# A change to a kernel

A Trainium2 kernel in raw Bass. Each change is traced through the code before it is run; then its result is given, and at the end why.

## The inputs

From the reference program:

~~~python
kernel_name = 'mk_adj_resnorm_d4_adj_r2_b6daa0'
~~~

The reference program's inputs, by name, type and shape:

~~~text
x: float32 [32, 256, 384]
adj: bool [32, 256, 256]
L0_gnn_W: float32 [12, 384, 32]
L0_gnn_b: float32 [32]
L0_gnn_w_src: float32 [12, 32, 1]
L0_gnn_w_dst: float32 [12, 32, 1]
L0_gnn_H_w: float32 [384, 384]
L0_gnn_H_b: float32 [384]
L1_gnn_Wq: float32 [384, 384]
L1_gnn_bq: float32 [384]
L1_gnn_Wk: float32 [384, 384]
L1_gnn_bk: float32 [384]
L1_gnn_Wv: float32 [384, 384]
L1_gnn_bv: float32 [384]
L1_gnn_Wf: float32 [384, 384]
L1_gnn_bf: float32 [384]
L2_gnn_Wq: float32 [384, 384]
L2_gnn_bq: float32 [384]
L2_gnn_Wk: float32 [384, 384]
L2_gnn_bk: float32 [384]
L2_gnn_Wv: float32 [384, 384]
L2_gnn_bv: float32 [384]
L2_gnn_Wf: float32 [384, 384]
L2_gnn_bf: float32 [384]
L3_gnn_Wq: float32 [384, 384]
L3_gnn_bq: float32 [384]
L3_gnn_Wk: float32 [384, 384]
L3_gnn_bk: float32 [384]
L3_gnn_Wv: float32 [384, 384]
L3_gnn_bv: float32 [384]
L3_gnn_Wf: float32 [384, 384]
L3_gnn_bf: float32 [384]
~~~

## The kernel

This version passes the check below. Parts that the changes do not touch are left out, as marked.

~~~python
import concourse.bass as bass
from concourse import mybir
from contextlib import ExitStack
F32 = mybir.dt.float32
F32R = mybir.dt.float32r
BF16 = mybir.dt.bfloat16
U8 = mybir.dt.uint8
ALU = mybir.AluOpType
ACT = mybir.ActivationFunctionType
P = 128
B, N, D = 32, 256, 384
NT = N // P
DC = D // P
# ... lines 14 to 16 left out
HEADS, HEAD_DIM = 6, 64
# ... lines 18 to 21 left out
START = 4
def at(per_unit, half, u, n):
    return half * (2 * per_unit) + (u * per_unit + n + START)
def start(eng, *sems):
    for s in sems:
        eng.sem_inc(s, START)
def f32(ap):
    return ap.bitcast(F32)
def every_slot(eng, first, slot):
    last = first + (HALVES - 1)
# ... lines 32 to 34 left out
        half = first + pair
# ... lines 36 to 42 left out
def held(eng, sem, value, passed):
    eng.wait_ge(sem, value)
# ... lines 45 to 49 left out
def gat_phase(nc, x, adj, y, w, w_sd, b_row, hb_rows, ident_dram, sel_dram, fold_dram):
    STEPS = 9
    GROUPS = GAT_HEADS // 2
    with ExitStack() as ctx:
        def sb(name, shape, dt=F32):
            return ctx.enter_context(nc.sbuf_tensor("g_" + name, shape, dt))
        def sem(name):
            return ctx.enter_context(nc.semaphore("g_" + name))
        x_sb = [sb(f"x{p}", [P, NT, D]) for p in range(2)]
# ... lines 59 to 89 left out
        residual = [sb(f"residual{p}", [P, NT, D]) for p in range(2)]
# ... lines 91 to 98 left out
        cx_ps = [ctx.enter_context(nc.psum_tensor(f"g_cx{i}", [P, 512], F32)) for i in range(2)]
        pj_ps = [ctx.enter_context(nc.psum_tensor(f"g_pj{i}", [P, 512], F32)) for i in range(2)]
        passed = sem("passed")
        x_loaded = [sem(f"x_loaded{p}") for p in range(2)]
        stored = [sem(f"stored{p}") for p in range(2)]
        consts_loaded = sem("consts_loaded")
        consts_ready, zeros_ready, half_ready = sem("consts_ready"), sem("zeros_ready"), sem("half_ready")
        w_hi_done, w_split, hb_ready = sem("w_hi_done"), sem("w_split"), sem("hb_ready")
        mask_ready, x_share, x_used = sem("mask_ready"), sem("x_share"), sem("x_used")
        pj_made = sem("pj_made")
        pj_hi = sem("pj_hi")
        hi_copied = sem("hi_copied")
        pj_read = sem("pj_read")
        back_made, back_read = sem("back_made"), sem("back_read")
        scores, lrelu, maxed = sem("scores"), sem("lrelu"), sem("maxed")
        exped, inverted = sem("exped"), sem("inverted")
        transposed, pt_hi_done, pt_split = sem("transposed"), sem("pt_hi_done"), sem("pt_split")
        contexts, ctx_read, ctx_bias, ctx_min, ctx_exp, elu_done = (
            sem("contexts"), sem("ctx_read"), sem("ctx_bias"), sem("ctx_min"), sem("ctx_exp"), sem("elu_done"))
        gate_done = sem("gate_done")
        gated, summed, bn, aggr = sem("gated"), sem("summed"), sem("bn"), sem("aggr")
        var_eps, rstd_done, ln_done = sem("var_eps"), sem("rstd_done"), sem("ln_done")
        X, H, TT, G, SD, LAST = 0, 2, 4, 6, 7, 8
        ALL = tuple(range(DC))
        PE_PLAN = {0: [(X, ALL)], 1: [], 2: [(X + 1, ALL)], 3: [(H, (0, 1))], 4: [(H, (2,))], 5: [(H + 1, (0, 1))], 6: [(H + 1, (2,))],
                   7: [(TT, ALL)], 8: [(TT + 1, ALL), (G, (0,))], 9: [(G, (1, 2))], 10: [(SD, ALL)], 11: [(LAST, ALL)]}
        PLAN = {j: k for j, made in PE_PLAN.items() for k, chunks in made if DC - 1 in chunks}
        BACK_PLAN = {4: 0, 5: 1}
        BANK = {X: 0, X + 1: 1, H: 0, H + 1: 0, TT: 1, TT + 1: 0, G: 1, SD: 0, LAST: 1}
        HI_STEPS = {H: 1, H + 1: 2, SD: 3}
# ... lines 129 to 131 left out
        def step(half, u, k):
            return at(STEPS, half, u, k)
# ... lines 134 to 140 left out
        def _(sp):
            def load(half, u):
                s = half * 2 + u
                sp.dma_start(x_sb[u][:, :, :], x[bass.ds(s, 1), :, :].rearrange("o (t p) d -> p (o t) d", p=P)).then_inc(x_loaded[u], 16)
                sp.dma_start(adj_sb[u][:, :, :], adj[bass.ds(s, 1), :, :].rearrange("o (t p) d -> p (o t) d", p=P)).then_inc(x_loaded[u], 16)
            def store(half, u):
                held(sp, ln_done, at(NT, half, u, NT), passed)
                sp.dma_start(y[bass.ds(half * 2 + u, 1), :, :].rearrange("o (t p) d -> p (o t) d", p=P), out_sb[u][:, :, :]).then_inc(stored[u], 16)
            start(sp, *stored)
            load(0, 0)
            for tile, source in ((ident, ident_dram), (sel, sel_dram), (fold, fold_dram), (w_stage, w), (sd_stage, w_sd), (hb_stage, hb_rows)):
                sp.dma_start(tile[:], source).then_inc(consts_loaded, 16)
            sp.dma_start(b_sb[:, :], b_row.partition_broadcast(P)).then_inc(consts_loaded, 16)
# ... lines 154 to 168 left out
            for u in range(2):
                sp.wait_ge(stored[u], 16 * HALVES + START)
        @block.gpsimd
        def _(pool):
# ... lines 173 to 176 left out
            def make_mask(half, u, prev):
                if prev:
                    pool.wait_ge(scores, at(GAT_HEADS, *prev, GAT_HEADS))
                held(pool, x_loaded[u], half * 32 + 32, passed)
                pool.tensor_scalar(mask[u][:, :, :], adj_sb[u][:, :, :], -1.0, -MASKED_GAT, ALU.add, ALU.mult).then_inc(mask_ready, 1)
            def inverse_std(half, u, eps):
                held(pool, aggr, at(NT, half, u, NT), passed)
                pool.tensor_scalar(var[:, :], mv[:, :, 1], eps, None, ALU.add).then_inc(var_eps, 1)
# ... lines 185 to 191 left out
            def total(half, u):
                held(pool, gated, at(1, half, u, 1), passed)
                pool.tensor_tensor(mix[:, :, :], mix[:, :, :], residual[u][:, :, :], ALU.add).then_inc(summed, 1)
            def share_of_x(half, u):
                pool.wait_ge(summed, at(1, half, u, -1))
                held(pool, gate_done, at(NT, half, u, NT), passed)
                pool.tensor_scalar(residual[u][:, :, :], gate[u][:, :, :], -1.0, 3.0, ALU.mult, ALU.add).then_inc(x_share, 1)
                pool.wait_ge(x_share, at(1, half, u, 1))
                pool.tensor_tensor(residual[u][:, :, :], residual[u][:, :, :], x_sb[u][:, :, :], ALU.mult).then_inc(x_used, 1)
            def layer_norm(half, u):
                pool.wait_ge(stored[u], half * 16 + START)
                held(pool, rstd_done, at(1, half, u, 1), passed)
                for t in range(NT):
                    pool.tensor_scalar(out_sb[u][:, t, :], mix[:, t, :], mv[:, t, 0:1], rstd[:, t:t + 1], ALU.subtract, ALU.mult).then_inc(ln_done, 1)
# ... lines 206 to 225 left out
        def _(act):
            start(act, pj_hi, lrelu, exped, pt_hi_done, ctx_read, ctx_exp, gate_done)
            act.wait_ge(consts_loaded, 7 * 16)
            for m in range(2):
                act.activation(w_hi[:, m], w_stage[:, m], ACT.Identity).then_inc(w_hi_done, 1)
            act.activation(sd_hi[:, :, :], sd_stage[:, :, :], ACT.Identity).then_inc(w_hi_done, 1)
            act.activation(hb_hi[:, :], hb_stage[:, :], ACT.Identity).then_inc(w_hi_done, 1)
            act.wait_ge(w_hi_done, 4)
            act.activation(hb[0:32, :], hb_hi[0:32, :], ACT.Identity)
            act.activation(ones[:, :], hb_stage[:, 0:P], ACT.Identity, scale=0.0, bias=1.0).then_inc(hb_ready, 1)
            act.wait_ge(zeros_ready, 2)
            def hi_of_step(half, u, k, prev):
                ps = pj_bank(k)
                act.wait_ge(pj_made, step(half, u, k) + 1)
                if k == SD:
                    act.activation(sd[u][:, :], ps[:, 0:N], ACT.Identity).then_inc(pj_hi, 1)
# ... lines 242 to 249 left out
                last.then_inc(pj_hi, 1)
            def gate_tanh(half, u, k):
# ... lines 252 to 254 left out
                act.wait_ge(pj_made, step(half, u, k) + 1)
                act.activation(gate[u][:, t, :], pj_bank(k)[:, 0:D], ACT.Tanh, scale=0.5).then_inc(gate_done, 1)
            def slot(cur, nxt, prev):
                for j in range(GAT_HEADS):
                    if cur:
                        act.wait_ge(scores, at(GAT_HEADS, *cur, j + 1))
                        act.wait_ge(exped, at(GAT_HEADS, *cur, j - 2))
                        act.activation(v_sb[:, j % 3], z_ps[j % 2][:, :, :], ACT.Relu, scale=-0.8).then_inc(lrelu, 1)
                    if head := behind(cur, prev, GAT_HEADS, j, 1):
                        half, u, h = head
                        act.wait_ge(maxed, at(GAT_HEADS, half, u, h + 1))
                        act.wait_ge(transposed, at(GAT_HEADS, half, u, h - 3))
                        for t in range(NT):
                            last = act.activation(exps[:, h % 4, t, :], v_sb[:, h % 3, t, :], ACT.Exp, scale=-1.0,
                                                  bias=nmax[:, u, h, t:t + 1], accum_out=sums[:, u, h, t:t + 1])
                        last.then_inc(exped, 1)
                    if nxt and PLAN.get(j) in HI_STEPS:
                        hi_of_step(*nxt, PLAN[j], prev)
                    if head := behind(cur, prev, GAT_HEADS, j, T_LAG):
# ... lines 274 to 276 left out
                        act.activation(pt_hi[:, h % 3], pt_ps[h % 2][:, :, :], ACT.Identity).then_inc(pt_hi_done, 1)
                    head = behind(cur, prev, GAT_HEADS, j, C_LAG)
                    if head and head[2] % 2 == 1:
# ... lines 280 to 282 left out
                        act.activation(ct[u][:, c, :], cx_ps[c % 2][:, 0:N], ACT.Identity).then_inc(ctx_read, 1)
# ... lines 284 to 286 left out
                    if nxt and PLAN.get(j) in (G, LAST):
                        gate_tanh(*nxt, PLAN[j])
            every_slot(act, 0, slot)
        @block.vector
        def _(dve):
            start(dve, pj_read, hi_copied, back_read, maxed, inverted, pt_split, ctx_min, elu_done, gated, bn, aggr)
# ... lines 293 to 295 left out
            dve.tensor_copy(sel_src[:, :, :], sel[:, 1, :].unsqueeze(2).to_broadcast([P, GAT_HEADS, N])).then_inc(consts_ready, 1)
            for m in range(2):
                dve.wait_ge(w_hi_done, m + 1)
                dve.tensor_tensor(w_lo[:, m], w_stage[:, m], f32(w_hi[:, m]), ALU.subtract).then_inc(w_split, 1)
            dve.wait_ge(w_hi_done, 3)
            dve.tensor_tensor(sd_lo[:, :, :], sd_stage[:, :, :], f32(sd_hi[:, :, :]), ALU.subtract).then_inc(w_split, 1)
            dve.wait_ge(w_hi_done, 4)
            dve.tensor_tensor(hb[32:64, :], hb_stage[32:64, :], f32(hb_hi[32:64, :]), ALU.subtract).then_inc(w_split, 1)
            def lo_of_step(half, u, k):
                ps = pj_bank(k)
                if k in COPY_STEPS:
                    hi, lo, first = (xt_hi, xt_lo, X) if k < H else (tt_hi, tt_lo, TT)
                    cols = slice((k - first) * P, (k - first + 1) * P)
                    src = ps[:, 0:D].rearrange("p (c n) -> p c n", c=DC)
                    dve.wait_ge(pj_made, step(half, u, k) + 1)
                    dve.tensor_copy(hi[:, :, cols], src).then_inc(hi_copied, 1)
                    dve.wait_ge(hi_copied, at(len(COPY_STEPS), half, u, COPY_STEPS[k]))
                    dve.tensor_tensor(lo[:, :, cols], src, f32(hi[:, :, cols]), ALU.subtract).then_inc(pj_read, 1)
                    return
                dve.wait_ge(pj_hi, at(len(HI_STEPS), half, u, HI_STEPS[k]))
                if k in (H, H + 1):
                    src = ps[:, 0:D].rearrange("p (c b e) -> p c b e", b=2, e=GAT_DIM)
                    for b, (hi, lo) in enumerate(parts(u, k - H)):
                        last = dve.tensor_tensor(lo, src[:, :, b, :], f32(hi), ALU.subtract)
                    last.then_inc(pj_read, 1)
                elif k == SD:
                    for q in (1, 3):
                        rows = slice(32 * q, 32 * q + 32)
                        last = dve.tensor_tensor(sd[u][rows, :], ps[rows, 0:N], f32(sd[u][rows, :]), ALU.subtract)
                    last.then_inc(pj_read, 1)
            def invert(half, u):
                dve.wait_ge(exped, at(GAT_HEADS, half, u, GAT_HEADS))
# ... lines 328 to 337 left out
            def elu_and_gate(half, u):
                dve.wait_ge(ctx_exp, at(1, half, u, 1))
                dve.scalar_tensor_tensor(cx[:, :, :], ce[:, :, :], -1.0, cx[:, :, :], ALU.add, ALU.max).then_inc(elu_done, 1)
                dve.wait_ge(elu_done, at(1, half, u, 1))
                dve.wait_ge(ln_done, at(NT, half, u, 0))
                dve.scalar_tensor_tensor(mix[:, :, :], gate[u][:, :, :], 1.0, cx[:, :, :], ALU.add, ALU.mult).then_inc(gated, 1)
# ... lines 344 to 350 left out
            def slot(cur, nxt, prev):
                for j in range(GAT_HEADS):
                    if cur:
                        held(dve, lrelu, at(GAT_HEADS, *cur, j + 1), passed)
                        for t in range(NT):
                            last = dve.tensor_tensor_reduce(
                                out=v_sb[:, j % 3, t, :], in0=z_ps[j % 2][:, t, :], in1=v_sb[:, j % 3, t, :], scale=-1.0,
                                scalar=BIG, op0=ALU.add, op1=ALU.min, accum_out=nmax[:, cur[1], j, t:t + 1])
                        last.then_inc(maxed, 1)
                    if prev and j - 1 in BACK_PLAN:
                        divide(*prev, BACK_PLAN[j - 1])
                    if prev and j == 9:
                        elu_and_gate(*prev)
                    if nxt and PLAN.get(j) in READ_STEPS:
                        lo_of_step(*nxt, PLAN[j])
                    if head := behind(cur, prev, GAT_HEADS, j, T_LAG):
                        half, u, h = head
                        dve.wait_ge(pt_hi_done, at(GAT_HEADS, half, u, h + 1))
                        dve.tensor_tensor(pt_lo[:, h % 3], pt_ps[h % 2][:, :, :], f32(pt_hi[:, h % 3]), ALU.subtract).then_inc(pt_split, 1)
# ... lines 370 to 377 left out
        def _(pe):
            start(pe, pj_made, back_made, scores, transposed, contexts)
            def make_step(half, u, k, chunks):
                ps = pj_bank(k)
                if chunks[0] == 0:
                    if k == X:
                        pe.wait_ge(pj_read, reads(half, u, SD) - len(READ_STEPS))
                    elif k == TT:
                        pe.wait_ge(back_read, at(NT, half, u, -NT))
                        pe.wait_ge(pj_hi, at(len(HI_STEPS), half, u, HI_STEPS[H + 1]))
                    elif k in (X + 1, LAST):
                        pe.wait_ge(gate_done, at(NT, half, u, 0 if k == X + 1 else 1))
                    else:
                        pe.wait_ge(pj_read, reads(half, u, {H: X, H + 1: H, TT + 1: H + 1, G: TT, SD: TT + 1}[k]))
                if k in (X, X + 1):
                    t = k - X
                    pe.wait_ge(x_loaded[u], half * 32 + 32)
                    for c in chunks:
                        last = pe.transpose(ps[:, c * P:(c + 1) * P], x_sb[u][:, t, c * P:(c + 1) * P], ident[:, :])
                elif k in (H, H + 1, G, LAST):
# ... lines 398 to 400 left out
                    for c in chunks:
                        last = product(pe, ps[:, 0:D], (xt_hi[:, c, rows], xt_lo[:, c, rows]), (w_hi[:, m, c, :], w_lo[:, m, c, :]),
                                       first=c == 0, last=m == 0 and c == DC - 1)
                    if m == 1 and DC - 1 in chunks:
                        last = pe.matmul(ps[:, 0:D], ones[:, :], hb[:, :], start=False, stop=True)
                elif k in (TT, TT + 1):
                    t = k - TT
                    for c in chunks:
                        last = pe.transpose(ps[:, c * P:(c + 1) * P], th[:, t, c * P:(c + 1) * P], ident[:, :])
                else:
                    for c in chunks:
                        last = product(pe, ps[:, 0:N], (sd_hi[:, c, :], sd_lo[:, c, :]), (tt_hi[:, c, :], tt_lo[:, c, :]),
                                       first=c == 0, last=c == DC - 1)
                if DC - 1 in chunks:
                    last.then_inc(pj_made, 1)
            def make_back(half, u, t, cur, nxt):
                if t == 0:
                    pe.wait_ge(ctx_read, at(GROUPS, half, u, GROUPS))
                    if nxt:
                        pe.wait_ge(pj_read, reads(*nxt, X + 1))
                    else:
                        pe.wait_ge(gate_done, at(NT, *(cur or (half, u)), NT))
                else:
                    pe.wait_ge(back_read, at(NT, half, u, t))
                for c in range(GROUPS):
                    last = pe.matmul(back_bank[:, c * 2 * GAT_DIM:(c + 1) * 2 * GAT_DIM], ct[u][:, c, t * P:(t + 1) * P], fold[:, :], start=True, stop=True)
                last.then_inc(back_made, 1)
            def slot(cur, nxt, prev):
                for j in range(GAT_HEADS):
                    if cur:
                        half, u = cur
                        if j == 0:
                            pe.wait_ge(pj_read, reads(half, u, SD))
                            pe.wait_ge(mask_ready, at(1, half, u, 1))
                        pe.wait_ge(maxed, at(GAT_HEADS, half, u, j - 1))
# ... lines 436 to 443 left out
                    if head := behind(cur, prev, GAT_HEADS, j, T_LAG):
                        half, u, h = head
                        pe.wait_ge(exped, at(GAT_HEADS, half, u, h + 1))
# ... lines 447 to 451 left out
                    if head := behind(cur, prev, GAT_HEADS, j, C_LAG):
# ... lines 453 to 457 left out
                        for kt in range(NT):
                            for part in (pt_lo, pt_hi):
                                last = pe.matmul(cx_ps[c % 2][:, 0:N], h_split[u][:, kt, h, :], part[:, h % 3, kt, :],
# ... lines 461 to 463 left out
                    if prev and j in BACK_PLAN:
                        make_back(*prev, BACK_PLAN[j], cur, nxt)
# ... lines 466 to 470 left out
def attention_phase(nc, y, adj, w, b_col, b_row, ident_dram):
    STEPS = 7
    Q, K, V, O = range(4)
    with ExitStack() as ctx:
        def sb(name, shape, dt=F32):
            return ctx.enter_context(nc.sbuf_tensor("a_" + name, shape, dt))
        def sem(name):
            return ctx.enter_context(nc.semaphore("a_" + name))
        x_sb = [sb(f"x{p}", [P, NT, D]) for p in range(2)]
        adj_sb = [sb(f"adj{p}", [P, NT, N], U8) for p in range(2)]
# ... lines 481 to 488 stand in the diff
        qk_hi = [sb(f"qk_hi{p}", [P, DC, 2, N], F32R) for p in range(2)]
        qk_lo = [sb(f"qk_lo{p}", [P, DC, 2, N], F32R) for p in range(2)]
        v = sb("v", [P, NT, D])
        v_hi = [sb(f"v_hi{p}", [P, NT, HEADS, P], F32R) for p in range(2)]
        v_lo = [sb(f"v_lo{p}", [P, NT, HEADS, P], F32R) for p in range(2)]
        logits = sb("logits", [P, 2, NT, N])
        probs = sb("probs", [P, 4, NT, N])
        nmax = sb("nmax", [P, 2, HEADS, NT])
        sums = sb("sums", [P, 2, HEADS, NT])
        recs = sb("recs", [P, 2, HEADS, NT])
        pt_hi, pt_lo = sb("pt_hi", [P, 2, NT, N], F32R), sb("pt_lo", [P, 2, NT, N], F32R)
        ct_hi, ct_lo = sb("ct_hi", [P, DC, N], F32R), sb("ct_lo", [P, DC, N], F32R)
        residual = [sb(f"residual{p}", [P, NT, D]) for p in range(2)]
# ... lines 502 to 507 left out
        s_ps = [ctx.enter_context(nc.psum_tensor(f"a_s{i}", [P, NT, N], F32)) for i in range(2)]
        pt_ps = [ctx.enter_context(nc.psum_tensor(f"a_pt{i}", [P, NT, N], F32)) for i in range(2)]
        cx_ps = [ctx.enter_context(nc.psum_tensor(f"a_cx{i}", [P, 512], F32)) for i in range(2)]
        pj_ps = [ctx.enter_context(nc.psum_tensor(f"a_pj{i}", [P, 512], F32)) for i in range(2)]
        passed = sem("passed")
        x_loaded = [sem(f"x_loaded{p}") for p in range(2)]
        stored = [sem(f"stored{p}") for p in range(2)]
        ident_loaded, w_loaded = sem("ident_loaded"), sem("w_loaded")
        half_ready, zeros_ready = sem("half_ready"), sem("zeros_ready")
        w_hi_done, w_split, b_ready = sem("w_hi_done"), sem("w_split"), sem("b_ready")
        mask_ready, x_biased = sem("mask_ready"), sem("x_biased")
# ... lines 519 to 524 stand in the diff
        inverted, normed = sem("inverted"), sem("normed")
        transposed, pt_hi_done, pt_split = sem("transposed"), sem("pt_hi_done"), sem("pt_split")
        contexts, ct_hi_done, ct_split = sem("contexts"), sem("ct_hi_done"), sem("ct_split")
        bn, aggr, var_eps, rstd_done, ln_done = sem("bn"), sem("aggr"), sem("var_eps"), sem("rstd_done"), sem("ln_done")
        X, C, VS = 0, 2, 5
        HI_STEPS = VS
        BACK_AT = VS
        PLAN = {0: X, 2: C + 1, 3: C + 2, 5: VS + 1}
        LATE_PLAN = {0: X + 1, 1: C, 4: VS}
        BACK_PLAN, LATE_BACK_PLAN = {4: 1}, {3: 0}
        T_LAG, C_LAG = 2, 3
        W_DMAS = 3 * 16
        def step(half, u, k):
            return at(STEPS, half, u, k)
        def pj_bank(u, k):
            return pj_ps[(u + 1 + k) % 2]
        def back_bank(u, t):
            return pj_ps[(u + 1 + BACK_AT + t) % 2]
        def head_rows(h):
            return slice((h % 2) * HEAD_DIM, (h % 2 + 1) * HEAD_DIM)
        def samples(half, u):
            return y[bass.ds(half * 2 + u, 1), :, :].rearrange("o (t p) d -> p (o t) d", p=P)
        block = ctx.enter_context(nc.Block())
        def layers(eng, begin, slot):
            with eng.Fori(0, LAYERS) as layer:
                begin(layer)
                every_slot(eng, layer * HALVES, slot)
        @block.sync
        def _(sp):
            def load(pair, u):
                sp.dma_start(x_sb[u][:, :, :], samples(pair, u)).then_inc(x_loaded[u], 16)
# ... lines 556 to 563 stand in the diff
            def load_again(half, u, pair):
                held(sp, x_biased, at(1, half, u, 1), passed)
                load(pair, u)
            def layer_samples(layer, more):
                first = layer * HALVES
                for u in range(2):
                    load_again(first, u, 1)
                with sp.Fori(0, HALVES - 2) as pair:
# ... lines 572 to 580 left out
            start(sp, *stored)
            sp.dma_start(ident[:, :], ident_dram).then_inc(ident_loaded, 16)
# ... lines 583 to 585 left out
            with sp.Fori(0, LAYERS - 1) as layer:
                held(sp, w_split, layer * 4 + 4, passed)
                held(sp, b_ready, layer + 1, passed)
                load_weights(layer + 1)
                layer_samples(layer, True)
            layer_samples(LAYERS - 1, False)
            for u in range(2):
                sp.wait_ge(stored[u], 16 * HALVES * LAYERS + START)
        @block.gpsimd
        def _(pool):
            start(pool, mask_ready, x_biased, v_split, rstd_done, var_eps, ln_done)
            pool.memset(half_neg[:, :], -0.5).then_inc(half_ready, 1)
            for p in range(2):
                pool.memset(f32(v_hi[p][:, :, :, :]), 0.0).then_inc(zeros_ready, 1)
                pool.memset(f32(v_lo[p][:, :, :, :]), 0.0).then_inc(zeros_ready, 1)
            pool.wait_ge(half_ready, 1)
            pool.wait_ge(zeros_ready, 4)
            def make_mask(half, u):
                held(pool, x_loaded[u], half * 32 + 32, passed)
                pool.tensor_scalar(mask[u][:, :, :], adj_sb[u][:, :, :], -1.0, -NEG * HEAD_DIM ** 0.5, ALU.add, ALU.mult).then_inc(mask_ready, 1)
            def add_output_bias(half, u):
# ... lines 607 to 613 stand in the diff
                src = v[:, t, :].rearrange("p (h two d) -> p h two d", two=2, d=HEAD_DIM)
                for s in range(2):
                    hi, lo = (x[u][:, t, s::2, s * HEAD_DIM:(s + 1) * HEAD_DIM] for x in (v_hi, v_lo))
                    last = pool.tensor_tensor(lo, src[:, :, s, :], f32(hi), ALU.subtract)
                last.then_inc(v_split, 1)
            def inverse_std(half, u, eps):
                held(pool, aggr, at(NT, half, u, NT), passed)
                pool.tensor_scalar(var[:, :], mv[:, :, 1], eps, None, ALU.add).then_inc(var_eps, 1)
                pool.wait_ge(var_eps, at(1, half, u, 1))
                pool.tensor_tensor(rstd[:, :], var[:, :], half_neg[:, :], ALU.pow).then_inc(rstd_done, 1)
            def layer_norm(half, u):
                pool.wait_ge(stored[u], half * 16 + START)
                held(pool, rstd_done, at(1, half, u, 1), passed)
                for t in range(NT):
                    pool.tensor_scalar(out_sb[u][:, t, :], mix[:, t, :], mv[:, t, 0:1], rstd[:, t:t + 1], ALU.subtract, ALU.mult).then_inc(ln_done, 1)
            def begin(layer):
                pool.wait_ge(b_ready, layer + 1)
            def slot(cur, nxt, prev):
                for j in range(HEADS):
                    if nxt and j == 0:
                        make_mask(*nxt)
                    if nxt and j == 5:
                        add_output_bias(*nxt)
                        for t in range(NT):
                            low_v(*nxt, t)
                    if prev and j == 4:
                        inverse_std(*prev, EPS)
                        layer_norm(*prev)
# ... lines 642 to 653 stand in the diff
                    last.then_inc(v_hi_done, 1)
                    return
                act.wait_ge(pj_made, step(half, u, k) + 1)
                if k < C:
                    cols = slice((k - X) * P, (k - X + 1) * P)
                    act.activation(xt_hi[:, :, cols], ps[:, 0:D].rearrange("p (c n) -> p c n", c=DC), ACT.Identity).then_inc(pj_hi, 1)
                else:
                    c = k - C
                    for m in (Q, K):
                        last = act.activation(qk_hi[u][:, c, m, :], ps[:, m * N:(m + 1) * N], ACT.Identity, bias=bc[:, m, c:c + 1])
                    last.then_inc(pj_hi, 1)
            def begin(layer):
                act.wait_ge(w_loaded, layer * W_DMAS + W_DMAS)
                act.wait_ge(back_made, layer * (NT * B) + START)
                for m in range(4):
                    act.activation(w_hi[:, m], w_stage[:, m], ACT.Identity).then_inc(w_hi_done, 1)
                act.wait_ge(b_ready, layer + 1)
                act.wait_ge(zeros_ready, 4)
            def slot(cur, nxt, prev):
                for j in range(HEADS):
                    if nxt and j - 1 in LATE_PLAN:
                        hi_of_step(*nxt, LATE_PLAN[j - 1])
                    if head := behind(cur, prev, HEADS, j, 1):
                        half, u, h = head
                        i = (HEADS * u + h) % 4
                        act.wait_ge(maxed, at(HEADS, half, u, h + 1))
                        act.wait_ge(transposed, at(HEADS, half, u, h - 3))
                        for t in range(NT):
                            last = act.activation(probs[:, i, t, :], logits[:, h % 2, t, :], ACT.Exp, scale=-1.0,
                                                  bias=nmax[:, u, h, t:t + 1], accum_out=sums[:, u, h, t:t + 1])
                        last.then_inc(exped, 1)
                    if nxt and j in PLAN and PLAN[j] < VS:
                        hi_of_step(*nxt, PLAN[j])
                    if head := behind(cur, prev, HEADS, j, T_LAG):
                        half, u, h = head
                        act.wait_ge(transposed, at(HEADS, half, u, h + 1))
                        act.wait_ge(contexts, at(HEADS, half, u, h - 1))
                        act.activation(pt_hi[:, h % 2], pt_ps[h % 2][:, :, :], ACT.Identity).then_inc(pt_hi_done, 1)
                    head = behind(cur, prev, HEADS, j, C_LAG)
                    if head and head[2] % 2 == 1:
                        half, u, h = head
# ... lines 695 to 701 stand in the diff
        @block.vector
        def _(dve):
# ... lines 704 to 715 stand in the diff
                    dve.tensor_tensor(xt_lo[:, :, cols], ps[:, 0:D].rearrange("p (c n) -> p c n", c=DC), f32(xt_hi[:, :, cols]), ALU.subtract).then_inc(pj_read, 1)
                else:
                    c = k - C
                    for m in (Q, K):
                        last = dve.scalar_tensor_tensor(qk_lo[u][:, c, m, :], ps[:, m * N:(m + 1) * N], bc[:, m, c:c + 1],
                                                        f32(qk_hi[u][:, c, m, :]), ALU.add, ALU.subtract)
                    last.then_inc(pj_read, 1)
            def normalise(half, u, h):
                dve.wait_ge(exped, at(HEADS, half, u, h + 1))
                dve.reciprocal(recs[:, u, h, :], sums[:, u, h, :]).then_inc(inverted, 1)
                dve.wait_ge(inverted, at(HEADS, half, u, h + 1))
                for t in range(NT):
                    last = dve.tensor_scalar(probs[:, (HEADS * u + h) % 4, t, :], probs[:, (HEADS * u + h) % 4, t, :], recs[:, u, h, t:t + 1], None, ALU.mult)
                last.then_inc(normed, 1)
# ... lines 730 to 738 stand in the diff
                    dve.tensor_tensor(w_lo[:, m], w_stage[:, m], f32(w_hi[:, m]), ALU.subtract).then_inc(w_split, 1)
            def add_back(half, u, t):
                dve.wait_ge(x_biased, at(1, half, u, 1))
                dve.wait_ge(ln_done, at(NT, half, u, 0))
                dve.wait_ge(back_made, at(NT, half, u, t + 1))
                dve.tensor_tensor(mix[:, t, :], back_bank(u, t)[:, 0:D], residual[u][:, t, :], ALU.add).then_inc(back_read, 1)
            def statistics(half, u):
# ... lines 746 to 751 left out
            def slot(cur, nxt, prev):
                for j in range(HEADS):
                    if cur:
                        half, u = cur
                        if j == 0:
                            dve.wait_ge(mask_ready, at(1, half, u, 1))
                        dve.wait_ge(scores, at(HEADS, half, u, j + 1))
                        held(dve, exped, at(HEADS, half, u, j - 1), passed)
                        for t in range(NT):
                            last = dve.tensor_tensor_reduce(
# ... lines 762 to 774 stand in the diff
                    if head := behind(cur, prev, HEADS, j, T_LAG):
                        half, u, h = head
                        dve.wait_ge(pt_hi_done, at(HEADS, half, u, h + 1))
                        dve.tensor_tensor(pt_lo[:, h % 2], pt_ps[h % 2][:, :, :], f32(pt_hi[:, h % 2]), ALU.subtract).then_inc(pt_split, 1)
                    head = behind(cur, prev, HEADS, j, C_LAG)
                    if head and head[2] % 2 == 1:
# ... lines 781 to 787 stand in the diff
        @block.tensor
# ... lines 789 to 797 stand in the diff
                    pe.wait_ge(x_loaded[u], half * 32 + 32)
                    for c in range(DC):
                        last = pe.transpose(ps[:, c * P:(c + 1) * P], x_sb[u][:, t, c * P:(c + 1) * P], ident[:, :])
                elif k < VS:
                    cols = slice((k - C) * P, (k - C + 1) * P)
                    for m in (Q, K):
                        for c in range(DC):
                            last = product(pe, ps[:, m * N:(m + 1) * N], (w_hi[:, m, c, cols], w_lo[:, m, c, cols]), (xt_hi[:, c, :], xt_lo[:, c, :]),
                                           first=c == 0, last=c == DC - 1)
                else:
                    rows = slice((k - VS) * P, (k - VS + 1) * P)
                    for c in range(DC):
# ... lines 810 to 822 stand in the diff
                    last = product(pe, back_bank(u, t)[:, 0:D], (ct_hi[:, c, rows], ct_lo[:, c, rows]), (w_hi[:, O, c, :], w_lo[:, O, c, :]),
                                   first=c == 0, last=c == DC - 1)
                last.then_inc(back_made, 1)
            def begin(layer):
                pe.wait_ge(w_split, layer * 4 + 4)
                pe.wait_ge(back_read, layer * (NT * B) + START)
            def slot(cur, nxt, prev):
                for j in range(HEADS):
# ... lines 831 to 837 stand in the diff
                            nodes = slice(t * P, (t + 1) * P)
                            last = product(pe, s_ps[j % 2][:, t, :], (qk_hi[u][rows, c, Q, nodes], qk_lo[u][rows, c, Q, nodes]),
                                           (qk_hi[u][rows, c, K, :], qk_lo[u][rows, c, K, :]))
                        last.then_inc(scores, 1)
# ... lines 842 to 848 stand in the diff
                        pe.wait_ge(normed, at(HEADS, half, u, h + 1))
                        pe.wait_ge(pt_split, at(HEADS, half, u, h - 1))
                        for t in range(NT):
                            for kt in range(NT):
                                last = pe.transpose(pt_ps[h % 2][:, kt, t * P:(t + 1) * P], probs[:, i, t, kt * P:(kt + 1) * P], ident[:, :])
                        last.then_inc(transposed, 1)
                    if head := behind(cur, prev, HEADS, j, C_LAG):
                        half, u, h = head
                        c = h // 2
                        pe.wait_ge(pt_split, at(HEADS, half, u, h + 1))
                        if h == 0:
                            pe.wait_ge(v_split, at(NT, half, u, NT))
                        if h % 2 == 0:
                            pe.wait_ge(ct_split, at(DC, half, u, c - 1))
                        for kt in range(NT):
                            last = product(pe, cx_ps[(3 * u + c) % 2][:, 0:N], (v_hi[u][:, kt, h, :], v_lo[u][:, kt, h, :]),
                                           (pt_hi[:, h % 2, kt, :], pt_lo[:, h % 2, kt, :]),
                                           first=h % 2 == 0 and kt == 0, last=h % 2 == 1 and kt == NT - 1)
                        last.then_inc(contexts, 1)
# ... lines 868 to 874 stand in the diff
def build(nc, x, adj, gat_w, gat_sd, gat_b, gat_hb, att_w, att_b_col, att_b_row, ident, sel, fold, y):
    gat_phase(nc, x, adj, y, gat_w, gat_sd, gat_b, gat_hb, ident, sel, fold)
    attention_phase(nc, y, adj, att_w, att_b_col, att_b_row, ident)
def kernel(**inputs):
    import numpy as np
    import concourse.bacc as bacc
    from concourse.bass_utils import run_bass_kernel_spmd
    a = {name: np.asarray(value) for name, value in inputs.items()}
    def rows_in(mats):
        return np.ascontiguousarray(np.stack([m.reshape(DC, P, -1) for m in mats]).transpose(2, 0, 1, 3))
    w_heads = a["L0_gnn_W"].transpose(1, 0, 2).reshape(D, D)
    w_sd = np.zeros((D, P), np.float32)
# ... lines 887 to 890 left out
    sel = np.zeros((P, 2, GAT_HEADS), np.float32)
    for h in range(GAT_HEADS):
        for q in range(4):
            sel[32 * q + h, q // 2, h] = 1.0
    names = [f"L{layer}_gnn_" for layer in range(1, LAYERS + 1)]
    arrays = {
        "x": np.ascontiguousarray(a["x"]),
        "adj": np.ascontiguousarray(a["adj"]),
        "gat_w": rows_in([w_heads, a["L0_gnn_H_w"].T]),
        "gat_sd": rows_in([w_sd])[:, 0],
# ... lines 901 to 908 stand in the diff
    }
    arrays = {n: np.ascontiguousarray(v) for n, v in arrays.items()}
    nc = bacc.Bacc("TRN2", target_bir_lowering=False, num_devices=1)
    drams = [nc.dram_tensor(n, v.shape, mybir.dt.from_np(v.dtype), kind="ExternalInput").ap() for n, v in arrays.items()]
    y = nc.dram_tensor("y", (B, N, D), F32, kind="ExternalOutput").ap()
    build(nc, *drams, y)
    return run_bass_kernel_spmd(nc, [arrays], core_ids=[0]).results[0]["y"]
~~~

## The check

Each version is built for the chip and then run in the instruction-level simulator with its race detector on. The run must end, and the outputs must be finite and agree with the reference within bounds. A version can fail by a data race, a semaphore race, a deadlock, NaN or inf, wrong values, a read of memory that it has not written, or a refusal by the build. The simulator fills memory that was never written with NaN and refuses most reads of bytes that still belong to an earlier tile.

## Change 1, to the kernel above

~~~diff
--- before.py
+++ after.py
@@ -481,8 +481,8 @@
         mask = [sb(f"mask{p}", [P, NT, N]) for p in range(2)]
         w_stage = sb("w_stage", [P, 4, DC, D])
         w_hi, w_lo = sb("w_hi", [P, 4, DC, D], F32R), sb("w_lo", [P, 4, DC, D], F32R)
-        bc_stage, br_stage = sb("bc_stage", [P, 2, DC]), sb("br_stage", [P, 2, D])
-        bc, br = sb("bc", [P, 2, DC]), sb("br", [P, 2, D])
+        bc_stage, br_stage = sb("bc_stage", [P, 3, DC]), sb("br_stage", [P, D])
+        bc, br = sb("bc", [P, 3, DC]), sb("br", [P, D])
         ident = sb("ident", [P, P])
         half_neg = sb("half_neg", [P, NT])
         xt_hi, xt_lo = sb("xt_hi", [P, DC, N], F32R), sb("xt_lo", [P, DC, N], F32R)
@@ -519,6 +519,7 @@
         pj_made = sem("pj_made")
         pj_hi = sem("pj_hi")
         pj_read = sem("pj_read")
+        v_read = sem("v_read")
         back_made, back_read = sem("back_made"), sem("back_read")
         v_hi_done, v_split = sem("v_hi_done"), sem("v_split")
         scores, maxed, exped = sem("scores"), sem("maxed"), sem("exped")
@@ -556,8 +557,8 @@
                 sp.dma_start(adj_sb[u][:, :, :], adj[bass.ds(pair * 2 + u, 1), :, :].rearrange("o (t p) d -> p (o t) d", p=P)).then_inc(x_loaded[u], 16)
             def load_weights(layer):
                 sp.dma_start(w_stage[:, :, :, :], w[bass.ds(layer, 1), :, :].rearrange("o p n -> p (o n)").rearrange("p (m c n) -> p m c n", m=4, c=DC)).then_inc(w_loaded, 16)
-                sp.dma_start(bc_stage[:, :, :], b_col[bass.ds(layer, 1), :, :].rearrange("o p n -> p (o n)").rearrange("p (m c) -> p m c", m=2)).then_inc(w_loaded, 16)
-                sp.dma_start(br_stage[:, :, :], b_row[bass.ds(layer, 1), :].rearrange("o n -> (o n)").rearrange("(m n) -> m n", m=2).partition_broadcast(P)).then_inc(w_loaded, 16)
+                sp.dma_start(bc_stage[:, :, :], b_col[bass.ds(layer, 1), :, :].rearrange("o p n -> p (o n)").rearrange("p (m c) -> p m c", m=3)).then_inc(w_loaded, 16)
+                sp.dma_start(br_stage[:, :], b_row[bass.ds(layer, 1), :].rearrange("o n -> (o n)").partition_broadcast(P)).then_inc(w_loaded, 16)
             def store(half, pair, u):
                 held(sp, ln_done, at(NT, half, u, NT), passed)
                 sp.dma_start(samples(pair, u), out_sb[u][:, :, :]).then_inc(stored[u], 16)
@@ -607,7 +608,7 @@
                 pool.wait_ge(pj_made, step(half, u, C))
                 pool.wait_ge(back_read, at(NT, half, u, -NT))
                 for t in range(NT):
-                    last = pool.tensor_tensor(residual[u][:, t, :], x_sb[u][:, t, :], br[:, 1, :], ALU.add)
+                    last = pool.tensor_tensor(residual[u][:, t, :], x_sb[u][:, t, :], br[:, :], ALU.add)
                 last.then_inc(x_biased, 1)
             def low_v(half, u, t):
                 pool.wait_ge(v_hi_done, at(NT, half, u, t + 1))
@@ -642,12 +643,15 @@
             layers(pool, begin, slot)
         @block.scalar
         def _(act):
-            start(act, pj_hi, v_hi_done, exped, pt_hi_done, ct_hi_done)
+            start(act, pj_hi, v_read, v_hi_done, exped, pt_hi_done, ct_hi_done)
             def hi_of_step(half, u, k):
                 ps = pj_bank(u, k)
                 if k >= VS:
                     t = k - VS
-                    act.wait_ge(pj_read, step(half, u, k) + 1)
+                    act.wait_ge(pj_made, step(half, u, k) + 1)
+                    act.wait_ge(v_split, at(NT, half, u, 0))
+                    act.activation(v[:, t, :], ps[:, 0:D], ACT.Identity).then_inc(v_read, 1)
+                    act.wait_ge(v_read, at(NT, half, u, t + 1))
                     src = v[:, t, :].rearrange("p (h two d) -> p h two d", two=2, d=HEAD_DIM)
                     for s in range(2):
                         last = act.activation(v_hi[u][:, t, s::2, s * HEAD_DIM:(s + 1) * HEAD_DIM], src[:, :, s, :], ACT.Identity)
@@ -695,7 +699,7 @@
                         c = h // 2
                         act.wait_ge(contexts, at(HEADS, half, u, h + 1))
                         act.wait_ge(back_made, at(NT, half, u, 0))
-                        act.activation(ct_hi[:, c, :], cx_ps[(3 * u + c) % 2][:, 0:N], ACT.Identity).then_inc(ct_hi_done, 1)
+                        act.activation(ct_hi[:, c, :], cx_ps[(3 * u + c) % 2][:, 0:N], ACT.Identity, bias=bc[:, V, c:c + 1]).then_inc(ct_hi_done, 1)
                     if nxt and j in PLAN and PLAN[j] >= VS:
                         hi_of_step(*nxt, PLAN[j])
             layers(act, begin, slot)
@@ -704,12 +708,6 @@
             start(dve, pj_read, back_read, maxed, inverted, normed, pt_split, ct_split, bn, aggr)
             def lo_of_step(half, u, k):
                 ps = pj_bank(u, k)
-                if k >= VS:
-                    t = k - VS
-                    dve.wait_ge(pj_made, step(half, u, k) + 1)
-                    dve.wait_ge(v_split, at(NT, half, u, 0))
-                    dve.tensor_tensor(v[:, t, :], ps[:, 0:D], br[:, 0, :], ALU.add).then_inc(pj_read, 1)
-                    return
                 dve.wait_ge(pj_hi, at(HI_STEPS, half, u, k + 1))
                 if k < C:
                     cols = slice((k - X) * P, (k - X + 1) * P)
@@ -730,9 +728,10 @@
             def begin(layer):
                 dve.wait_ge(w_loaded, layer * W_DMAS + W_DMAS)
                 dve.wait_ge(x_biased, layer * B + START)
-                dve.wait_ge(pj_hi, layer * (HI_STEPS * B) + START)
+                dve.wait_ge(ct_hi_done, layer * (DC * B) + START)
+                dve.wait_ge(ct_split, layer * (DC * B) + START)
                 dve.tensor_copy(bc[:, :, :], bc_stage[:, :, :])
-                dve.tensor_copy(br[:, :, :], br_stage[:, :, :]).then_inc(b_ready, 1)
+                dve.tensor_copy(br[:, :], br_stage[:, :]).then_inc(b_ready, 1)
                 dve.wait_ge(b_ready, layer + 1)
                 for m in range(4):
                     dve.wait_ge(w_hi_done, layer * 4 + m + 1)
@@ -762,13 +761,13 @@
                                 out=logits[:, j % 2, t, :], in0=s_ps[j % 2][:, t, :], in1=mask[u][:, t, :], scale=-HEAD_DIM ** -0.5,
                                 scalar=BIG, op0=ALU.add, op1=ALU.min, accum_out=nmax[:, u, j, t:t + 1])
                         last.then_inc(maxed, 1)
-                    if nxt and j - 1 in LATE_PLAN:
+                    if nxt and LATE_PLAN.get(j - 1, VS) < VS:
                         lo_of_step(*nxt, LATE_PLAN[j - 1])
                     if prev and j - 1 in LATE_BACK_PLAN:
                         add_back(*prev, LATE_BACK_PLAN[j - 1])
                     if head := behind(cur, prev, HEADS, j, 1):
                         normalise(*head)
-                    if nxt and j in PLAN:
+                    if nxt and PLAN.get(j, VS) < VS:
                         lo_of_step(*nxt, PLAN[j])
                     if prev and j in BACK_PLAN:
                         add_back(*prev, BACK_PLAN[j])
@@ -781,7 +780,8 @@
                         half, u, h = head
                         c = h // 2
                         dve.wait_ge(ct_hi_done, at(DC, half, u, c + 1))
-                        dve.tensor_tensor(ct_lo[:, c, :], cx_ps[(3 * u + c) % 2][:, 0:N], f32(ct_hi[:, c, :]), ALU.subtract).then_inc(ct_split, 1)
+                        dve.scalar_tensor_tensor(ct_lo[:, c, :], cx_ps[(3 * u + c) % 2][:, 0:N], bc[:, V, c:c + 1],
+                                                 f32(ct_hi[:, c, :]), ALU.add, ALU.subtract).then_inc(ct_split, 1)
                     if prev and j == 4:
                         statistics(*prev)
             layers(dve, begin, slot)
@@ -789,9 +789,11 @@
         def _(pe):
             def make_step(half, u, k):
                 ps = pj_bank(u, k)
-                n = step(half, u, k)
-                pe.wait_ge(pj_read, n if k == C else n - 1)
-                if k in (BACK_AT, BACK_AT + 1):
+                if k in (X, X + 1):
+                    pe.wait_ge(v_read, at(NT, half, u, k - X - 1))
+                elif k < VS:
+                    pe.wait_ge(pj_read, at(HI_STEPS, half, u, k if k == C else k - 1))
+                else:
                     pe.wait_ge(back_read, at(NT, half, u, k - BACK_AT - 3))
                 if k < C:
                     t = k - X
@@ -810,13 +812,13 @@
                         last = product(pe, ps[:, 0:D], (xt_hi[:, c, rows], xt_lo[:, c, rows]), (w_hi[:, V, c, :], w_lo[:, V, c, :]),
                                        first=c == 0, last=c == DC - 1)
                 last.then_inc(pj_made, 1)
-            def make_back(half, u, t, nxt):
+            def make_back(half, u, t, cur, nxt):
                 if t == 0:
                     pe.wait_ge(ct_split, at(DC, half, u, DC))
                 if nxt:
-                    pe.wait_ge(pj_read, step(*nxt, BACK_AT - 1 + t))
+                    pe.wait_ge(pj_read, at(HI_STEPS, *nxt, BACK_AT - 1 + t))
                 else:
-                    pe.wait_ge(pj_read, step(half, u, STEPS))
+                    pe.wait_ge(v_read, at(NT, *(cur or (half, u)), NT))
                     pe.wait_ge(back_read, at(NT, half, u, 0))
                 rows = slice(t * P, (t + 1) * P)
                 for c in range(DC):
@@ -831,7 +833,7 @@
                     if cur:
                         half, u = cur
                         if j == 0:
-                            pe.wait_ge(pj_read, step(half, u, VS))
+                            pe.wait_ge(pj_read, at(HI_STEPS, half, u, HI_STEPS))
                         pe.wait_ge(maxed, at(HEADS, half, u, j - 1))
                         c, rows = j // 2, head_rows(j)
                         for t in range(NT):
@@ -842,7 +844,7 @@
                     if nxt and j in PLAN:
                         make_step(*nxt, PLAN[j])
                     if prev and j in BACK_PLAN:
-                        make_back(*prev, BACK_PLAN[j], nxt)
+                        make_back(*prev, BACK_PLAN[j], cur, nxt)
                     if head := behind(cur, prev, HEADS, j, T_LAG):
                         half, u, h = head
                         i = (HEADS * u + h) % 4
@@ -868,7 +870,7 @@
                     if nxt and j in LATE_PLAN:
                         make_step(*nxt, LATE_PLAN[j])
                     if prev and j in LATE_BACK_PLAN:
-                        make_back(*prev, LATE_BACK_PLAN[j], nxt)
+                        make_back(*prev, LATE_BACK_PLAN[j], cur, nxt)
             start(pe, pj_made, back_made, scores, transposed, contexts)
             pe.wait_ge(ident_loaded, 16)
             layers(pe, begin, slot)
@@ -901,8 +903,8 @@
         "gat_b": np.tile(a["L0_gnn_b"], GAT_HEADS),
         "gat_hb": np.concatenate([np.tile(np.concatenate([a["L0_gnn_H_b"][None], np.zeros((31, D), np.float32)]), (2, 1))]),
         "att_w": np.stack([rows_in([a[n + m] for m in ("Wq", "Wk", "Wv", "Wf")]).reshape(P, -1) for n in names]),
-        "att_b_col": np.stack([rows_in([a[n + m].reshape(D, 1) for m in ("bq", "bk")]).reshape(P, -1) for n in names]),
-        "att_b_row": np.stack([np.concatenate([a[n + m] for m in ("bv", "bf")]) for n in names]),
+        "att_b_col": np.stack([rows_in([a[n + m].reshape(D, 1) for m in ("bq", "bk", "bv")]).reshape(P, -1) for n in names]),
+        "att_b_row": np.stack([a[n + "bf"] for n in names]),
         "ident": np.eye(P, dtype=np.float32),
         "sel": sel,
         "fold": np.kron(np.eye(2), np.tile(np.eye(GAT_DIM), (2, 1))).astype(np.float32),
~~~

### Trace

1. Hunks in order.
 - `bc_stage`/`bc` grow to [P, 3, DC]; `br_stage`/`br` shrink to [P, D].
 - New semaphore `v_read`.
 - The two bias loads take the new shapes.
 - Pool's `add_output_bias` reads `br[:, :]`.
 - ACT starts `v_read`. In `hi_of_step`, k >= VS, it now copies PSUM to `v[:, t, :]`, increments `v_read` and waits on it.
 - ACT's `ct_hi` gains `bias=bc[:, V, c:c + 1]`.
 - DVE loses the VS branch of `lo_of_step`; `pj_read` falls from 7 to 5 increments per unit.
 - DVE `begin` waits on `ct_hi_done` and `ct_split` instead of `pj_hi`.
 - The DVE plan filters skip VS steps; `ct_lo` becomes a `scalar_tensor_tensor` with the bias.
 - PE `make_step`, `make_back` and `slot` waits are recounted.
 - Host arrays: `bv` moves to the column array, and `att_b_row` is `bf` alone.

2. Shapes. `rows_in` on three [D, 1] vectors gives [P, 3, DC, 1], reshaped to 9 columns, and the load splits `(m c)` with m=3. `att_b_row` is [LAYERS, 384] and is broadcast into [P, 384]. `w_loaded` still gets three DMAs per layer, matching `W_DMAS = 3 * 16`. These agree.

3. Does moving bv after attention change values? `normalise` multiplies `probs` by the reciprocal sums before the transposes, so each row sums to 1 and P(V + bv) = PV + bv. `cx_ps` holds chunk c with features on partitions (heads 2c and 2c+1 by `head_rows` order), and `bc[:, V, c]` holds feature c*128+p. `ct_hi` rounds cx+bv, and `ct_lo` takes (cx+bv)-hi. The values are right. The new DVE operand set is one PSUM tensor, one SBUF tensor and a [P,1] scalar: at most one PSUM tensor input, which the Trainium skill's PSUM page allows.

4. `bc` reuse across layers. Old readers are ACT `qk_hi` and `ct_hi`, and DVE `qk_lo` and `ct_lo`. DVE `begin` waits on `ct_hi_done` at layer*(3*32)+4, the last ACT reader in ACT order, and on `ct_split` at the same count. `br` is covered by `x_biased` at layer*32+4. These waits are met by work of the previous layer only, so they form no cycle.

5. Buffer `v`. ACT writes `v[:, t]` after `v_split` reaches at(2, half, u, 0), meaning Pool finished the previous unit's reads. Its own earlier reads precede those through `v_hi_done`, on which Pool waits. The write-to-read on ACT goes through the wait on `v_read` at t+1. `v_hi[u]` belonged to unit n-1, whose contexts ACT has already awaited for `ct_hi`. This part is ordered.

6. Bank bookkeeping. `pj_bank` is (u+1+k)%2. For unit 0 (u=0), steps 0 to 6 use banks 1,0,1,0,1,0,1; for u=1 they use 0,1,0,1,0,1,0. X takes the bank of the previous unit's VS: `v_read` at n = -1 means that unit's first copy is done. X+1 waits for both. C waits for two `pj_read`, C+1 for two, C+2 for three (X, X+1, C), and each protects its bank. These close.

7. `make_back` with `nxt`: t=0 waits for `pj_read` 4 (through C+1), and its bank is that of k=3. t=1 waits for 5, and its bank is that of k=4. In the drain it waits for the `v_read` of cur and the earlier `back_read`. Both close.

8. Now VS and VS+1. The old code waited `pe.wait_ge(pj_read, n if k == C else n - 1)` for every step, with `back_read` in addition. The new code has only `pe.wait_ge(back_read, at(NT, half, u, k - BACK_AT - 3))`. In a middle trip, nxt = unit n+1 and prev = n-1 have the same u. The value is one back read of n-1 for VS and two for VS+1. Those reads follow `make_back`, which itself waited for `pj_read` 4 or 5 of nxt. So C+1 and C+2 are covered transitively whenever `prev` exists.

9. What covers them when `prev` is absent? For unit 0 the VS value is at(2, 0, 0, -3) = 0+0-3+4 = 1, and VS+1 gives 2. DVE's `start(dve, pj_read, back_read, ...)` already gave 4, and PE `begin` had itself waited for `back_read` >= 4 at layer 0. The wait holds nothing back.

10. First trip by hand, with nxt = unit 0 and no cur or prev (the body of `every_slot` is left out; but unit 0 of the first layer can have no earlier unit to project back).
 - PE j=0: X into bank 1, X+1 into bank 0.
 - j=1: C into bank 1, after `pj_read` 6.
 - j=2: C+1 into bank 0, after `pj_read` 6.
 - j=3: C+2 into bank 1, after `pj_read` 7, which says C was read.
 - j=4: VS into bank 0, after `back_read` 1.

 Bank 0 still holds C+1, which ACT reads in `act.activation(qk_hi[u][:, c, m, :], ps[...])` and DVE reads in `dve.scalar_tensor_tensor(qk_lo[u][:, c, m, :], ps[...])`. The DVE read raises `pj_read` to 8, and PE has waited only for 7.

11. Might another wait order them? With cur None there are no scores, transposes or contexts, so PE meets no `maxed`, `normed` or `pt_split` wait. The VS branch prints only `rows` and `product`. `x_loaded` is waited on only for k < C, and `w_split` in `begin` is earlier. Nothing on PE depends on the fourth read. VS+1 at j=5 overwrites bank 1 in the same way, while C+2's reads (`pj_read` 9) have not been awaited. The eighteen-product stretch of C+2 may give time in practice, but that is no order.

12. Unit 1, also without prev: PE's transposes at j=4 wait `normed` for head 2, issued by DVE after its C+1 read at j=2, so VS has indirect cover. The hole is thus in the fill slot, repeated at each layer's first unit.

13. Is a deadlock met first? VS on ACT waits on `pj_made`, Pool waits on `v_hi_done`, and the `pj_read` counts of 5 per unit match every recounted wait, including the scores' at(5, half, u, 5). No cycle appears. The forecast is an unordered PE write against ACT and DVE reads of the same `pj_ps` bank in the fill slot, also a PSUM bank collision by the Trainium skill's PSUM page. Wrong values would only follow from an unlucky schedule, so the race report should be first.

Verdict before the run: it fails with a data race (chance of passing: 9 in 100).

### Result

The version failed with a data race.

~~~text
PsumBankConflict: PSUM bank conflict (core 0): Activation READ(a_pj0) and the earlier PE WRITE(a_pj0) both use PSUM bank 6, partitions 0-31, and nothing orders them: the earlier instruction is PE instruction #7709 and engine Activation is only synchronized with PE instructions through #7690.
Prior Instruction I-4968 :  PE Matmult wait:S[a_back_read]>=R[PE_tmp_4965] out=[dt.float32@a_pj0_set:[[512, 128], [1, 384]]] in=[dt.float32r@a_w_hi_set+2304:[[4608, 128], [1, 384]], dt.float32r@a_xt_lo_set:[[768, 128], [1, 128]]] start_tensor_calc=True stop_tensor_calc=False tile_size=(128, 128) tile_position=(0, 0) 
Current Instruction I-3668 : ACT Activation wait:S[a_pj_made]>=R[Activation_tmp_3665] out=[dt.float32r@a_qk_hi0_set+512:[[1536, 128], [1, 256]]] in=[dt.float32@a_pj0_set:[[512, 128], [1, 256]], dt.float32@a_bc_set+1:[[9, 128], [1, 1]], 1, 0] func=ActivationFunctionType.Identity 
~~~

## Trying a fix

Step 10 found this: PE's VS write to `a_pj0`, waiting only on `a_back_read`, meets ACT's C+1 read. Both V steps need their `pj_read` wait back. The same cut unorders Pool's `mask[u]` rewrite from DVE's head-5 read; `maxed` must cover it.

~~~diff
--- before.py
+++ after.py
@@ -602,5 +602,7 @@
             pool.wait_ge(half_ready, 1)
             pool.wait_ge(zeros_ready, 4)
-            def make_mask(half, u):
+            def make_mask(half, u, prev):
+                if prev:
+                    pool.wait_ge(maxed, at(HEADS, *prev, HEADS))
                 held(pool, x_loaded[u], half * 32 + 32, passed)
                 pool.tensor_scalar(mask[u][:, :, :], adj_sb[u][:, :, :], -1.0, -NEG * HEAD_DIM ** 0.5, ALU.add, ALU.mult).then_inc(mask_ready, 1)
@@ -633,5 +635,5 @@
                 for j in range(HEADS):
                     if nxt and j == 0:
-                        make_mask(*nxt)
+                        make_mask(*nxt, prev)
                     if nxt and j == 5:
                         add_output_bias(*nxt)
@@ -792,7 +794,7 @@
                 if k in (X, X + 1):
                     pe.wait_ge(v_read, at(NT, half, u, k - X - 1))
-                elif k < VS:
+                else:
                     pe.wait_ge(pj_read, at(HI_STEPS, half, u, k if k == C else k - 1))
-                else:
+                if k >= VS:
                     pe.wait_ge(back_read, at(NT, half, u, k - BACK_AT - 3))
                 if k < C:
~~~

VS now waits for four reads of its unit and VS+1 for five, so C+1 and C+2 have left their banks. Before `mask[u]` is rewritten, `maxed` counts all six heads of `prev`, the last unit with that `u`. Both waits name work that the old chain also required, so a deadlock is unlikely. The remaining risk is another order that ran through DVE's removed V step, or one in a left-out line. Chance of passing: 85 in 100.

The patched version passed the check.

The pass fits the cure of the reported bank conflict: the writes now wait for the readers, and the value bias stays deferred. "The same cut" is wrong for `mask[u]`: that order went with DVE's V read and ACT's `act.wait_ge(pj_read, step(half, u, k) + 1)`. No run tested the patch without its `maxed` hunk, so the pass does not show that this hunk is needed, and the patched version was not run on a chip.

## Why change 1 failed

The deciding rule is that a bank's new writer must wait for the last readers of its old data. The passing kernel did so with `pj_read` at `n - 1`, which for VS is 4 reads of the unit and for VS+1 is 5.

A second rule concerns `mask[u]`: Pool may rewrite it only after DVE's six heads of `prev` have read it. `make_mask` itself waited only for `x_loaded`. Before the change DVE read VS+1 at j=5, after head 5's mask read. ACT waited for that `pj_read`, and Pool's `low_v` waited for ACT's `v_hi_done`. With V copied by ACT straight after `pj_made`, that chain is gone. No message reports this pair; it is read from the printed lines and rests on the left-out `every_slot` for which units share a slot.

A chip is exposed too. By the Trainium skill's PSUM page, a TensorE write meeting a ScalarE read in one bank and quadrant raises an error and mostly spoils the read, and a late read would find VS data. Not run.

The trace in hindsight. The trace's forecast was right. Step 10 decided it, and steps 9 and 11 supply the empty `back_read` wait and the missing indirect cover; all three hold on the reported pair.

Step 12's "The hole is thus in the fill slot" is too narrow: the change also left Pool's rewrite of `mask[u]` unordered after DVE's last read of it when `prev` exists, and no step looks at `mask`. Step 11's "eighteen-product stretch" rests on the left-out body of `product`: the printed loops make six calls, 2·3. The message's gap of 7709−7690 = 19 fits eighteen matmuls and then VS's first.

Steps 10 and 12 also rest on the left-out `every_slot` for the fill slot.

The patched version keeps the deferred value bias, so step 3's answer holds in the simulator.

To carry over. When a wait on a PSUM bank's readers is replaced by one on a later pipeline stage, evaluate the new wait in the fill slot, where that stage has no work and the start value may already satisfy it. Check every step that reuses the bank there. When work moves to another engine, also list the buffers that the removed waits ordered indirectly.
